# A change to a kernel

A Trainium2 kernel in Tile. Each change is traced through the code before it is run; then its result is given, and at the end why.

## The kernel

This version passes the check below. Parts that the changes do not touch are left out, as marked.

~~~python
from contextlib import ExitStack, nullcontext
import concourse.bass as bass
import concourse.tile as tile
from concourse import mybir
from concourse._compat import with_exitstack
from concourse.masks import make_identity
F32 = mybir.dt.float32
I32 = mybir.dt.int32
AF = mybir.ActivationFunctionType
ALU = mybir.AluOpType
AX = mybir.AxisListType
PSUM = bass.MemoryType.PSUM
P = 128
EPS = 1e-5
NOWHERE = 1 << 20
@with_exitstack
def kernel_body(
    ctx: ExitStack,
    tc: tile.TileContext,
    x: bass.AP,
    context: bass.AP,
    g_xattn: bass.AP,
# ... lines 23 to 32 left out
):
    nc = tc.nc
    B, L, D = x.shape
    M = context.shape[1]
    H, _, DK = w_qs.shape
    E, _, F = w1.shape
    assert (D, M, DK, H % 2, F % P) == (256, 64, 64, 0, 0)
    T = 4
    G = T * P
    NG = B * L // G
    GB = L // G
    NP = H // 2
    NC = D // P
    NF = F // P
    N = B * L
    S = 2 * P
    NS = (2 * N + E * (S - 1)) // S
    SPARE = NS - 2 * N // S
    HG = NG // 2
    NA = -(-(2 * HG * G - E * (S - 1)) // S)
    NB = NS - NA
    SIXES, FIVES = 6, 5
    NW = SIXES + FIVES
    OFTEN, RARELY = 20, 22
    HALF = P // 2
    SPAN = N + 6 * HALF
    BEHIND = 12 * S
    Q = 32
    RW = D + 8
    const = ctx.enter_context(tc.tile_pool(name="const", bufs=1))
    blocks = ctx.enter_context(tc.tile_pool(name="blocks", bufs=1))
    shares = {"group": 8, "weight": 7, "hidden": 2}
    soft = ctx.enter_context(tc.tile_pool(name="soft", bufs=2))
    npool = ctx.enter_context(tc.tile_pool(name="n", bufs=3))
    rows = ctx.enter_context(tc.tile_pool(name="rows", bufs=2))
    work = ctx.enter_context(tc.tile_pool(name="work", bufs=3))
    routed = ctx.enter_context(tc.tile_pool(name="routed", bufs=6))
    small = ctx.enter_context(tc.tile_pool(name="small", bufs=3))
    ps2 = ctx.enter_context(tc.tile_pool(name="ps2", bufs=2, space=PSUM))
    ps1 = ctx.enter_context(tc.tile_pool(name="ps1", bufs=4, space=PSUM))
    def block(shape, name, share):
        return blocks.tile(shape, F32, tag=share, bufs=shares[share], name=name)
    def bank(name, spare=False):
        if spare:
            return ps2.tile([P, 2, 512], F32, tag="ps2", name=name)[:, 0]
        return ps1.tile([P, 512], F32, tag="ps1", name=name)
    xf = x.rearrange("b l d -> (b l) d").rearrange("(g t p) d -> g p t d", p=P, t=T)
    of = out.rearrange("b l d -> (b l) d").rearrange("(g t p) d -> g p t d", p=P, t=T)
    ctx_sb = soft.tile([P, NC, D], F32, tag="pr", name="ctx_sb")
# ... lines 82 to 84 left out
    dram = ctx.enter_context(tc.tile_pool(name="dram", bufs=1, space=bass.MemoryType.DRAM))
    table_rows = E * SPAN + BEHIND
    table = dram.tile([table_rows, RW], F32, tag="table", name="table")
    outf = out.rearrange("b l d -> (b l) d")
    kept = [const.tile([P, T * RW], F32, tag=f"x{g}", name=f"x{g}") for g in range(NG)]
# ... lines 90 to 93 left out
    def later(load):
        for first in first_loads:
            tc.add_manual_dep(
                load.ins,
                first.ins.name,
                mybir.DependencyInfo(mybir.DependencyClass.Sync, mybir.DependencyReason.DATA),
                reason="in turn",
            )
        return load
    def load_heads(w, name, queues, share, heads_of):
        t = block([P, NC, H, DK], name, share)
        def load(heads):
            return [
                later(
                    queue.dma_start(
                        t[:, c, heads], w[heads, c * P : (c + 1) * P, :].rearrange("h p k -> p h k")
                    )
                )
                for c, queue in enumerate(queues)
            ]
# ... lines 114 to 118 left out
    wk, _ = next(load_wk)
# ... lines 120 to 128 left out
    ((wv, _),) = load_heads(w_vs, "wv", (nc.sync, nc.sync), "hidden", [slice(0, H)])
    bias = const.tile([P, D], F32, tag="bias", name="bias")
    nc.sync.dma_start(bias, b_proj.partition_broadcast(P))
    tg = const.tile([P, 2], F32, tag="tg", name="tg")
    nc.sync.dma_start(tg[:, 0:1], g_xattn.partition_broadcast(P))
    nc.sync.dma_start(tg[:, 1:2], g_ffn.partition_broadcast(P))
    W = P // T
    gw = const.tile([P, NC, W], F32, tag="gw", name="gw")
# ... lines 137 to 145 left out
    ident = const.tile([P, P], F32, tag="ident", name="ident")
# ... lines 147 to 149 left out
    eps = const.tile([P, 1], F32, tag="eps", name="eps")
    nc.vector.memset(eps, EPS)
    power = const.tile([P, 1], F32, tag="power", name="power")
    nc.vector.memset(power, -0.5)
    before = const.tile([P, E, E], F32, tag="before", name="before")
# ... lines 155 to 157 left out
    earlier = const.tile([P, P], F32, tag="earlier", name="earlier")
# ... lines 159 to 162 left out
    ones = const.tile([P, P], F32, tag="ones", name="ones")
    nc.gpsimd.memset(ones, 1.0)
    start_row = const.tile([P, E], F32, tag="start_row", name="start_row")
    nc.gpsimd.iota(start_row, pattern=[[SPAN, E]], base=0, channel_multiplier=0, allow_small_or_imprecise_dtypes=True)
    token = const.tile([P, N // P], I32, tag="token", name="token")
    nc.gpsimd.iota(token, pattern=[[P, N // P]], base=0, channel_multiplier=1)
    edge = const.tile([1, N // HALF + 1], F32, tag="edge", name="edge")
    nc.gpsimd.iota(edge, pattern=[[HALF, N // HALF + 1]], base=0, channel_multiplier=0, allow_small_or_imprecise_dtypes=True)
    slot_no = const.tile([1, NB], F32, tag="slot_no", name="slot_no")
    nc.gpsimd.iota(slot_no, pattern=[[1, NB]], base=0, channel_multiplier=0, allow_small_or_imprecise_dtypes=True)
    next_expert = const.tile([1, 3 * E], F32, tag="next_expert", name="next_expert")
# ... lines 174 to 176 left out
    second_half = const.tile([P, 1], I32, tag="second_half", name="second_half")
    nc.gpsimd.memset(second_half, 0)
    nc.gpsimd.memset(second_half[HALF:], 1)
    taken = const.tile([P, E], F32, tag="taken", name="taken")
# ... lines 181 to 186 left out
    empty = const.tile([P, RW], F32, tag="empty", name="empty")
# ... lines 188 to 191 left out
    def apart(tensor, dma, part=None, behind=()):
        writers = [writer for name in behind for writer in written[name]]
        tc.declare_no_dep(dma.ins, group=tensor, keep=writers, reason="different rows")
        tc.add_to_no_dep_group(tensor, dma.ins)
        for writer in writers:
            tc.add_manual_dep(
# ... lines 198 to 204 left out
    def clear(i, n):
        r = table_rows // P // n
        apart(
            "table",
            nc.sync.dma_start(
                table.rearrange("(i p r) w -> i p r w", p=P, r=r)[i],
                empty.unsqueeze(1).to_broadcast([P, r, RW]),
            ),
            "cleared",
        )
    def pinned(instruction, pin=True):
        if pin:
            tc.keep_in_program_order(instruction)
    def ln_stats(groups, name):
        n = len(groups) * T
        mv = small.tile([P, n, 2], F32, tag="mv", name=f"mv_{name}")
        for i in range(n):
            st = small.tile([P, 6], F32, tag="st", name=f"st_{name}_{i}")
# ... lines 223 to 225 left out
        rstd = small.tile([P, n, 1], F32, tag="rstd", name=f"rstd_{name}")
# ... lines 227 to 233 left out
    def ln_norm(g, stats, name):
        mv, rstd = stats[g]
        nT[g] = npool.tile([P, NC, G], F32, tag="nT", name=f"nT_{name}_{g}")
        first = g == 0 and name == "a"
# ... lines 238 to 240 left out
        elif first:
            keep = npool.tile([P, T, D], F32, tag="nT", name=f"keep_{name}_{g}")
        pt = [bank(f"pt_{name}_{g}_{c}", first) for c in range(NC)]
        for t in range(T):
            xn = keep[:, t, :] if keep is not None else work.tile([P, D], F32, tag="xn", name=f"xn_{name}_{g}_{t}")
# ... lines 246 to 258 left out
    def add_bias(g):
        nc.gpsimd.tensor_tensor(
            xg[g], xg[g], bias.unsqueeze(1).to_broadcast([P, T, D]), ALU.add
        )
    def transposed_context():
# ... lines 264 to 272 left out
        ctxT = npool.tile([P, NC, B * M], F32, tag="nT", name="ctxT")
# ... lines 274 to 290 left out
    def place_keys(p0, pk):
        pkv = pk.rearrange("p i (b m) -> p b i m", m=M)
        for j in range(2):
            rows = slice(j * DK, (j + 1) * DK)
            for h, to in enumerate(keys_of):
                to = to[rows, :, p0 : p0 + 2, j * M : (j + 1) * M]
                of = pkv[rows, h * B // 2 : (h + 1) * B // 2]
                copy = nc.vector.tensor_copy if j else nc.scalar.copy
                pinned(copy(to, of))
    def values(ctxT):
        n = 512 // P
        for b0 in range(0, B, 2):
            for p0 in range(0, NP, n):
# ... lines 304 to 321 left out
                yield
    def halves(name, share="group"):
        return [block([P, NP // 2, G], f"{name}_{i}", share) for i in range(2)]
    def of_pair(t, p):
        return t[p // (NP // 2)][:, p % (NP // 2), :]
# ... lines 327 to 340 left out
    def probabilities(g, t, qT):
        sc = ps2.tile([P, NP // 2, 2, 2, M], F32, tag="ps2", name=f"sc_{g}_{t}")
# ... lines 343 to 351 left out
        mx = small.tile([P, H], F32, tag="mx", name=f"mx_{g}_{t}")
        nc.vector.tensor_reduce(mx, scv, AX.X, ALU.max)
        pr = soft.tile([P, H, M], F32, tag="pr", name=f"pr_{g}_{t}")
        nc.vector.tensor_tensor(
            pr, scv, mx.unsqueeze(2).to_broadcast([P, H, M]), ALU.subtract
        )
        nc.scalar.activation(pr, pr, AF.Exp)
        sm = small.tile([P, H], F32, tag="sm", name=f"sm_{g}_{t}")
        nc.vector.tensor_reduce(sm, pr, AX.X, ALU.add)
        inverse = nc.vector.reciprocal(sm, sm)
        newest[:] = [
            nc.gpsimd.tensor_tensor(pr, pr, sm.unsqueeze(2).to_broadcast([P, H, M]), ALU.mult).ins,
            inverse.ins,
        ]
        return pr
    def transpose_probabilities(g, t, pr, aT):
        prv = pr.rearrange("p (i j) m -> p i (j m)", j=2)
        n = 512 // P
        for p0 in range(0, NP, n):
            pt = bank(f"pa_{g}_{t}_{p0}")
            for i in range(n):
                nc.tensor.transpose(pt[:, i * P : (i + 1) * P], prv[:, p0 + i, :], ident)
            nc.scalar.copy(
                aT[p0 // n][:, :, t * P : (t + 1) * P], pt.rearrange("p (i q) -> p i q", i=n)
            )
    def attend(g, pairs, qT, aT):
        for q in range(pairs[0] // 2, pairs[-1] // 2 + 1):
            po = [bank(f"po_{g}_{2 * q + j}") for j in range(2)]
            for r in range(2):
                for j in range(2):
                    half = slice(j * M, (j + 1) * M)
                    i = q * 2 + r
                    nc.tensor.matmul(
                        po[j][r * DK : (r + 1) * DK],
                        vs[half, g // GB, i, :],
                        of_pair(aT, i)[half],
                        start=True,
                        stop=True,
                    )
            for j in range(2):
                own = of_pair(qT, 2 * q + j)
                nc.vector.tensor_tensor(own, po[j], own, ALU.mult)
    def project(g, qT, t0):
        pp = bank(f"pp_{g}_{t0}").rearrange("p (t d) -> p t d", d=D)
        for i in range(2):
            t = t0 + i
            for p in range(NP):
                nc.tensor.matmul(
                    pp[:, i, :],
                    of_pair(qT, p)[:, t * P : (t + 1) * P],
# ... lines 402 to 408 left out
    R = GB * T
    def scores_of(shape, name):
        return small.tile([P] + shape, F32, tag=name.split("_")[0], bufs=1, name=name)
    def logits(g, lg):
        pl = bank(f"pl_{g}")[:, :P]
        for c in range(NC):
            for t in range(T):
                nc.tensor.matmul(
                    pl[t * W : (t + 1) * W],
                    gw[:, c, :],
                    nT[g][:, c, t * P : (t + 1) * P],
                    start=(c == 0),
                    stop=(c == NC - 1),
                )
        lT = work.tile([P, D], F32, tag="xn", name=f"lT_{g}")[:, :P]
        nc.vector.tensor_copy(lT, pl)
        pt = bank(f"pl_t_{g}")[:, :P]
        nc.tensor.transpose(pt, lT, ident)
        first = g % GB * T
        nc.vector.tensor_copy(
            lg[:, first : first + T], pt.rearrange("p (t w) -> p t w", w=W)[:, :, :E]
        )
    def route(lg, name):
        cmp = soft.tile([P, 2, R, E, E], F32, tag="pr", name=f"cmp_{name}")
        ahead, same = cmp[:, 0], cmp[:, 1]
        shape = [P, R, E, E]
        other = lg.unsqueeze(2).to_broadcast(shape)
        own = lg.unsqueeze(3).to_broadcast(shape)
        nc.vector.tensor_tensor(ahead, other, own, ALU.is_gt)
        nc.vector.tensor_tensor(same, other, own, ALU.is_equal)
        nc.vector.tensor_tensor(same, same, before.unsqueeze(1).to_broadcast(shape), ALU.mult)
        nc.vector.tensor_tensor(ahead, ahead, same, ALU.add)
        rank = scores_of([R, E], f"rank_{name}")
# ... lines 442 to 449 left out
        nc.vector.tensor_reduce(top, lg, AX.X, ALU.max)
        nc.vector.tensor_tensor(lg, lg, top.unsqueeze(2).to_broadcast([P, R, E]), ALU.subtract)
        nc.scalar.activation(lg, lg, AF.Exp)
        nc.vector.tensor_tensor(lg, lg, chosen, ALU.mult)
# ... lines 454 to 456 left out
        nc.vector.tensor_scalar(tot, tot, tg[:, 1:2], None, ALU.mult)
        weight = scores_of([R, E], f"weight_{name}")
        nc.vector.tensor_tensor(
            weight, lg, tot.unsqueeze(2).to_broadcast([P, R, E]), ALU.mult
        )
        return rank, weight, chosen, prior
    def place(groups, routing, name):
        rank, weight, chosen, prior = routing
        pr = bank(f"prow_{name}")[:, : R * E]
        nc.tensor.matmul(pr, earlier, chosen.rearrange("p t e -> p (t e)"), start=True, stop=False)
        nc.tensor.matmul(pr, ones, prior.rearrange("p t e -> p (t e)"), start=False, stop=True)
        row = scores_of([R, E], f"row_{name}")
        nc.vector.tensor_tensor(
            row,
            pr.rearrange("p (t e) -> p t e", e=E),
            start_row.unsqueeze(1).to_broadcast([P, R, E]),
            ALU.add,
        )
        of_choice = soft.tile([P, 2, 2, R, E], F32, tag="pr", name=f"of_choice_{name}")
        for k in range(2):
            nc.vector.scalar_tensor_tensor(of_choice[:, k, 0], rank, float(k), row, ALU.is_equal, ALU.mult)
            nc.vector.scalar_tensor_tensor(of_choice[:, k, 1], rank, float(k), weight, ALU.is_equal, ALU.mult)
        found = small.tile([P, 2, 2, R], F32, tag="found", bufs=1, name=f"found_{name}")
        nc.vector.tensor_reduce(found, of_choice, AX.X, ALU.add)
        to_row = routed.tile([P, 2, R], I32, tag="to_row", bufs=B, name=f"to_row_{name}")
# ... lines 482 to 486 left out
    def weigh(groups, places):
        _, found = places
        for i, g in enumerate(groups):
            for k in range(2):
                w = (D + 3, 0)[k]
                nc.vector.tensor_copy(
                    wider_rows[g][:, :, w : w + 1], found[:, k, 1, i * T : (i + 1) * T].unsqueeze(2)
                )
    def enter(groups, places, k, tiles):
        to_row, _ = places
# ... lines 497 to 509 left out
    def counts(name):
        pn = bank(f"pn_{name}")[:, :E]
        nc.tensor.matmul(pn, ones, taken, start=True, stop=True)
        count = const.tile([1, E], F32, tag=f"count_{name}", name=f"count_{name}")
        nc.vector.tensor_copy(count, pn[0:1, :])
        return count
    def edges_past(count, step, n, op, name, lowest=0):
        e = count.shape[1]
        full = soft.tile([1, e, n], F32, tag="pr", name=f"full_{name}")
        nc.vector.tensor_tensor(
            full,
            count.unsqueeze(2).to_broadcast([1, e, n]),
            edge[:, lowest : lowest + (n - 1) * step + 1 : step].unsqueeze(1).to_broadcast([1, e, n]),
            op,
        )
        past = const.tile([1, e], F32, tag=f"past_{name}", name=f"past_{name}")
        nc.vector.tensor_reduce(past, full, AX.X, ALU.add)
        return past
    def sum_before(slots, name):
        terms = soft.tile([1, E, E], F32, tag="pr", name=f"terms_{name}")
        nc.vector.tensor_tensor(
            terms, before[0:1], slots.unsqueeze(1).to_broadcast([1, E, E]), ALU.mult
        )
        total = const.tile([1, E], F32, tag=f"total_{name}", name=f"total_{name}")
        nc.vector.tensor_reduce(total, terms, AX.X, ALU.add)
        return total
    def vector(shape, name):
        return const.tile([1] + shape, F32, tag=name, name=name)
    def units_past(of, end, name):
        n, e = of.shape[1], end.shape[1]
        past = soft.tile([1, n, e], F32, tag="pr", name=f"behind_{name}")
        nc.vector.tensor_tensor(
            past,
            of.unsqueeze(2).to_broadcast([1, n, e]),
            end.unsqueeze(1).to_broadcast([1, n, e]),
            ALU.is_ge,
        )
        return past
    def sum_of_past(past, steps, out, name):
        n, e = past.shape[1:]
        terms = soft.tile([1, n, e], F32, tag="pr", name=f"steps_{name}")
        nc.vector.tensor_tensor(terms, past, steps.unsqueeze(1).to_broadcast([1, n, e]), ALU.mult)
        nc.vector.tensor_reduce(out, terms, AX.X, ALU.add)
    def early_table():
        count = counts("a")
        nc.vector.tensor_scalar(count, count, -float(S), None, ALU.add)
        slots = edges_past(count, 4, N // S, ALU.is_ge, "a")
        left = sum_before(slots, "a")
        nc.vector.tensor_scalar(left, left, -1.0, float(NA), ALU.mult, ALU.add)
        nc.vector.tensor_scalar(left, left, 0.0, None, ALU.max)
        nc.vector.tensor_tensor(slots, slots, left, ALU.min)
        end = sum_before(slots, "end_a")
        nc.vector.tensor_tensor(end, end, slots, ALU.add)
        skip = vector([E], "skip_a")
        nc.vector.tensor_scalar(skip, slots, -float(S), float(SPAN), ALU.mult, ALU.add)
        past = units_past(slot_no[:, :NA], end, "a")
        where = vector([2, NA], "where_a")
        nc.vector.tensor_reduce(where[:, 0], past, AX.X, ALU.add)
        nc.vector.tensor_scalar(where[:, 0], where[:, 0], float(E - 1), None, ALU.min)
        sum_of_past(past, skip, where[:, 1], "skip_a")
        nc.vector.scalar_tensor_tensor(
            where[:, 1], slot_no[:, :NA], float(S), where[:, 1], ALU.mult, ALU.add
        )
        table = const.tile([1, 2, NA], I32, tag="table_a", name="table_a")
        nc.vector.tensor_copy(table, where)
        return table, slots
    def late_table(done):
        count = counts("b")
        v = nc.vector
        def total(of, name):
            out = vector([1], name)
            v.tensor_reduce(out, of, AX.X, ALU.add)
            return out
        def granted(wanted, limit, name):
            given = sum_before(wanted, name)
            v.tensor_scalar(given, given, -1.0, limit, ALU.mult, ALU.add)
            v.scalar_tensor_tensor(given, given, 0.0, wanted, ALU.max, ALU.min)
            return given
        extra = edges_past(count, 1, N // HALF, ALU.is_gt, "halves")
        scaled = vector([E], "scaled")
        v.tensor_scalar(scaled, extra, float(HALF), None, ALU.mult)
        fours = edges_past(scaled, 4, N // S, ALU.is_ge, "fours", 4)
        v.scalar_tensor_tensor(extra, fours, -4.0, extra, ALU.mult, ALU.add)
        v.tensor_tensor(fours, fours, done, ALU.subtract)
        wanted = vector([E], "wanted")
        v.scalar_tensor_tensor(wanted, fours, -2.0, extra, ALU.mult, ALU.add)
# ... lines 596 to 598 left out
        beyond = total(fours, "beyond")
        v.tensor_scalar(beyond, beyond, -float(OFTEN), None, ALU.add)
        spare = total(extra, "spare")
        room = vector([1], "room")
        v.tensor_scalar(room, spare, -float(HALF), float(HALF * (2 * SIXES + FIVES)), ALU.mult, ALU.add)
        room = edges_past(room, 4, E, ALU.is_ge, "room4", 4)
        v.tensor_tensor(room, room, beyond, ALU.min)
        v.scalar_tensor_tensor(wanted, fours, 2.0, extra, ALU.mult, ALU.subtract)
        v.tensor_scalar(wanted, wanted, 5.5, None, ALU.is_gt)
        fewer = granted(wanted, room, "fewer")
        v.tensor_scalar(spare, spare, -float(2 * SIXES + FIVES), None, ALU.add)
        v.scalar_tensor_tensor(spare, beyond, -1.0, spare, ALU.mult, ALU.min)
        v.tensor_tensor(fours, fours, fewer, ALU.subtract)
        v.scalar_tensor_tensor(extra, fewer, 4.0, extra, ALU.mult, ALU.add)
        v.tensor_scalar(wanted, extra, 3.0, None, ALU.is_equal)
        more = granted(wanted, spare, "more")
        v.tensor_tensor(fours, fours, more, ALU.add)
        v.scalar_tensor_tensor(extra, more, -3.0, extra, ALU.mult, ALU.add)
        v.tensor_scalar(scaled, extra, float(HALF), None, ALU.mult)
        sixes = edges_past(scaled, 2, 4, ALU.is_ge, "sixes", 2)
        fives = vector([E], "fives")
        v.scalar_tensor_tensor(fives, sixes, -2.0, extra, ALU.mult, ALU.add)
        over = total(sixes, "over")
        v.tensor_scalar(over, over, -float(SIXES), None, ALU.add)
        left = total(fives, "left")
        v.tensor_scalar(left, left, -float(FIVES), None, ALU.add)
        v.scalar_tensor_tensor(left, over, -1.0, left, ALU.mult, ALU.min)
        raised = granted(fives, left, "raised")
        v.tensor_tensor(wanted, fours, sixes, ALU.subtract)
        v.tensor_tensor(wanted, wanted, fives, ALU.subtract)
        v.tensor_tensor(wanted, wanted, sixes, ALU.min)
        split = granted(wanted, over, "split")
        v.tensor_tensor(raised, raised, split, ALU.subtract)
        v.tensor_tensor(sixes, sixes, raised, ALU.add)
        v.tensor_tensor(fives, fives, raised, ALU.subtract)
        v.tensor_tensor(fives, fives, split, ALU.add)
        units = vector([3, E], "units")
# ... lines 636 to 638 left out
        v.scalar_tensor_tensor(wanted, units[:, 0], 2.0, units[:, 1], ALU.mult, ALU.add)
        v.tensor_tensor(extra, extra, wanted, ALU.subtract)
        v.scalar_tensor_tensor(fours, extra, 0.0, fours, ALU.is_gt, ALU.add)
        v.scalar_tensor_tensor(fours, extra, 4.0, fours, ALU.is_gt, ALU.add)
        v.tensor_tensor(fours, fours, units[:, 0], ALU.subtract)
        v.tensor_tensor(units[:, 2], fours, units[:, 1], ALU.subtract)
        sizes = (S + 2 * HALF, S + HALF, S)
        start = vector([3 * E + 1], "start")
# ... lines 647 to 653 left out
        skip = vector([3 * E], "skip")
        v.tensor_tensor(skip, start[:, 1:], start[:, : 3 * E], ALU.subtract)
        for k in range(3):
            of = skip[:, k * E : (k + 1) * E]
            v.scalar_tensor_tensor(of, units[:, k], -float(sizes[k]), of, ALU.mult, ALU.add)
        end = vector([3, E], "end")
        for k in range(3):
# ... lines 661 to 664 left out
        in_use = const.tile([1, 1], I32, tag="in_use", name="in_use")
        v.tensor_copy(in_use, end[:, 2, E - 1 :])
        gap = vector([3], "gap")
        v.tensor_tensor(gap[:, 0:1], n_wide, n_six, ALU.subtract)
        v.tensor_scalar(gap[:, 1:2], n_six, -float(SIXES), None, ALU.add)
        v.tensor_scalar(gap[:, 2:3], gap[:, 0:1], float(SIXES), None, ALU.add)
# ... lines 671 to 689 left out
        table = const.tile([1, 3, NB], I32, tag="table_b", name="table_b")
        nc.vector.tensor_copy(table, where)
        return table, in_use
    flat = [t[:, : T * D].rearrange("p (t d) -> p t d", d=D) for t in kept]
    inputs = [flat[g][:, i : i + 2] for i in (0, 2) for g in range(HG - 1)], flat[HG:] + flat[2:HG]
    def places(s):
        late, at = (0, s) if s < NA else (1, s - NA)
        return inputs[late][at % len(inputs[late])][:, : 3 if is_wide(s) else 2]
    issued = []
    def tokens_of(s):
        return HG * G if s < NA else N
    def is_wide(s):
        return NA <= s < NA + NW
    def is_half(s):
        return NA + SIXES <= s < NA + NW
    def number(s, row, top):
        of, i = (tables[0], s) if s < NA else (tables[1], s - NA)
        _, values = nc.values_load_multi_w_load_instructions(
            of[0:1, row, i : i + 1],
            engines=[mybir.EngineType.SP],
            min_val=0,
            max_val=top,
            bass_reorder=False,
        )
        return values[0]
    def behind_loads():
        return tc.issue_after(issued[-1]) if issued else nullcontext()
    def load_tokens(s):
        blocks = 3 if is_wide(s) else 2
        ids = routed.tile([P, 3, 2, 2], F32, tag="ids", name=f"ids_{s}")[:, :blocks]
        xin = places(s)
        parts = [(1, 0, 2), (2, 2, 3)][: blocks - 1]
        behind = ["cleared", "table0"] if s < NA else ["cleared", "table0", "table1"]
        assert entered >= (HG if s < NA else NG) * T * 2
        inq = xin.rearrange("p t (i w) -> p (t i) w", w=D // 4)
        for row, first, last in parts:
            n = HALF if row == 2 and is_half(s) else (last - first) * P
            with behind_loads():
                r = number(s, row, table_rows - n)
            of = table[bass.ds(r, n), :]
            for k, w in enumerate((0, D + 2)):
                for p in range(0, P, min(n, P)):
                    rows_of = slice(p, p + min(n, P))
                    with tc.issue_after(load.ins) if k or p else nullcontext():
                        load = nc.sync.dma_start(
                            ids[rows_of, first:last, k],
                            of[:, w : w + 2].rearrange("(t p) c -> p t c", p=min(n, P)),
                        )
                    apart("table", load, behind=behind)
            for c in range(P // Q):
                with tc.issue_after(load.ins):
                    load = nc.sync.dma_start(
                        inq[c * Q : (c + 1) * Q, first * 4 : first * 4 + n // Q],
                        of[:, 2 + c * (D // 4) : 2 + (c + 1) * (D // 4)].rearrange("(i j) w -> j i w", j=Q),
                    )
                apart("table", load, behind=behind)
            issued[:] = [load.ins]
        return ids, xin
    def load_weights(s):
        with behind_loads():
            e = number(s, 0, E - 1)
        w = s - NA
        share = "weight" if s < NA or w % 2 == 0 else "group"
        a = block([P, NC, F], f"w1_{s}", share)
        nc.sync.dma_start(a, w1[bass.ds(e, 1)].rearrange("o (p c) f -> p (o c) f", p=P))
        b = block([P, NF, D], f"w2_{s}", share)
        issued[:] = [
            nc.sync.dma_start(b, w2[bass.ds(e, 1)].rearrange("o (c p) d -> p (o c) d", p=P)).ins
        ]
        return a, b
    def behind_softmax():
        return tc.issue_after(newest[0]) if newest else nullcontext()
    def behind_sums():
        return tc.issue_after(newest[1]) if newest else nullcontext()
    def transposed(s, xin):
        blocks = xin.shape[1]
        n = S + HALF if is_half(s) else blocks * P
        pool, tag = (rows, "xT") if blocks == 2 else (npool, "nT")
        xT = pool.tile([P, NC, n], F32, tag=tag, name=f"xT_{s}")
        nc.vector.transpose(
            xT.rearrange("p c (i j) -> p i c j", j=Q),
            xin.rearrange("p t (i m c) -> p (t i) c m", c=NC, m=Q)[:, : n // Q],
        )
        return xT
    def hidden(s, a, xT):
        n = xT.shape[2]
        if is_wide(s):
            share = "hidden" if (s - NA) % 2 == 0 else "group"
            hT = [block([P, NF // 2, n], f"hT_{s}_{i}", share) for i in range(2)]
        else:
            hT = [block([P, NF, n], f"hT_{s}", "hidden")]
        per_tile = NF // len(hT)
        step = 4 if attention_ends and not is_wide(s) else 2
        for f0 in range(0, NF, step):
            if not attention_ends:
                ph = bank(f"ph_{s}_{f0}").rearrange("p (i n) -> p i n", i=2)
            elif is_wide(s):
                ph = ps2.tile([P, 2, 512], F32, tag="ps2", name=f"ph_{s}_{f0}")[:, :, :n]
            else:
                ph = ps2.tile([P, step, n], F32, tag="ps2", name=f"ph_{s}_{f0}")
            for i in range(step):
                f = f0 + i
                for c in range(NC):
                    nc.tensor.matmul(
                        ph[:, i, :],
                        a[:, c, f * P : (f + 1) * P],
                        xT[:, c, :],
                        start=(c == 0),
                        stop=(c == NC - 1),
                    )
            f1 = f0 % per_tile
            nc.scalar.activation(hT[f0 // per_tile][:, f1 : f1 + step, :], ph, AF.Silu)
            yield hT
    attention_ends = False
    def by_quarters(s):
        return NA <= s < NA + OFTEN - 2
    def quarter_sums(s, b, hT):
        half = [hT[0][:, : NF // 2], hT[0][:, NF // 2 :]] if len(hT) == 1 else hT
        h = [[half[f][:, :, t * P : (t + 1) * P] for f in range(2)] for t in range(2)]
        w = [[b[:, f * NF // 2 : (f + 1) * NF // 2, d * P : (d + 1) * P] for d in range(2)] for f in range(2)]
        sh = block([P, 4, NF // 2, P], f"sh_{s}", "weight")
        sw = block([P, 4, NF // 2, P], f"sw_{s}", "weight")
        for out_, in0, in1, op in (
            (sh[:, 0], h[1][0], h[1][1], ALU.add),
            (sh[:, 1], sh[:, 0], h[0][0], ALU.subtract),
            (sh[:, 2], h[0][0], h[1][0], ALU.subtract),
            (sh[:, 3], h[0][1], sh[:, 1], ALU.subtract),
            (sw[:, 0], w[0][1], w[0][0], ALU.subtract),
            (sw[:, 1], w[1][1], sw[:, 0], ALU.subtract),
            (sw[:, 2], w[1][1], w[0][1], ALU.subtract),
            (sw[:, 3], w[1][0], sw[:, 1], ALU.subtract),
        ):
            nc.vector.tensor_tensor(out_, in0, in1, op)
        return h, w, sh, sw
    def pair_of_blocks(s, ids, y, sums, scatter):
        h, w, sh, sw = sums
        weight = [ids[:, t, 0, 0:1] for t in range(2)]
        scaled = [work.tile([P, D], F32, tag="xn", name=f"q_{s}_{i}") for i in range(2)]
        plain, other = (t.rearrange("p (t d) -> p t d", d=P) for t in scaled)
        out_of = [[y[:, t, d * P : (d + 1) * P] for d in range(2)] for t in range(2)]
        def product(to, left, right, onto=False):
            for f in range(NF // 2):
                nc.tensor.matmul(
                    to,
                    left[:, f, :],
                    right[:, f, :],
                    start=not onto and f == 0,
                    stop=f == NF // 2 - 1,
                    skip_group_check=onto,
                )
        def weighted(to, of, t, plus):
            nc.vector.scalar_tensor_tensor(to, of, weight[t], plus, ALU.mult, ALU.add)
        q = [bank(f"q_{s}_{i}")[:, :P] for i in range(4)]
        product(q[0], h[0][0], w[0][0])
        for t in range(2):
            nc.scalar.activation(plain[:, t], q[0], AF.Copy, scale=weight[t])
        product(q[1], sh[:, 1], sw[:, 1])
        for t in range(2):
            weighted(plain[:, t], q[1], t, plain[:, t])
        product(q[2], sh[:, 2], sw[:, 2])
        weighted(other[:, 1], q[2], 1, plain[:, 1])
        product(q[3], sh[:, 0], sw[:, 0])
        weighted(out_of[1][1], q[3], 1, other[:, 1])
        yield
        product(q[0], h[0][1], w[1][0], True)
        nc.scalar.activation(out_of[0][0], q[0], AF.Copy, scale=weight[0])
        product(q[2], h[1][1], sw[:, 3], True)
        weighted(out_of[1][0], q[2], 1, plain[:, 1])
        scatter(1)
        product(q[3], sh[:, 3], w[1][1], True)
        weighted(out_of[0][1], q[3], 0, plain[:, 0])
        scatter(0)
        yield
    def combine(s, ids, b, y, hT, sums):
        blocks = ids.shape[1]
        n = tokens_of(s)
        of_rows = ids.bitcast(I32)
# ... lines 867 to 871 left out
            if is_half(s):
                half_row = of_rows[:, 2, 0, 1:2]
                nc.vector.tensor_tensor(half_row, half_row, half_row, ALU.add)
                nc.vector.tensor_tensor(half_row, half_row, second_half, ALU.add)
        behind = [f"slot{s - 1}"] if s else ["out0"]
        if s == NA:
            behind.append("out1")
        gathered = None
        if s == NA + OFTEN - 1:
            gathered = flat[0]
            for t in range(blocks):
                gather = nc.gpsimd.indirect_dma_start(
                    out=gathered[:, t],
                    out_offset=None,
                    in_=outf[:n],
                    in_offset=bass.IndirectOffsetOnAxis(ap=of_rows[:, t, 0, 1:2], axis=0),
                    bounds_check=n - 1,
                    oob_is_err=False,
                )
                apart("out", gather, behind=behind)
        def width(t):
            return D // 2 if t == 2 and is_half(s) else D
        def scatter(t):
            w = width(t)
            rows_of = n * D // w
            with behind_softmax():
                rows_added = nc.gpsimd.indirect_dma_start(
                    out=outf.rearrange("n (h d) -> (n h) d", d=w)[:rows_of],
                    out_offset=bass.IndirectOffsetOnAxis(ap=of_rows[:, t, 0, 1:2], axis=0),
                    in_=y[:, t, :w],
                    in_offset=None,
                    bounds_check=rows_of - 1,
                    oob_is_err=False,
                    compute_op=ALU.bypass if gathered is not None else ALU.add,
                )
            apart("out", rows_added, f"slot{s}", behind=behind)
        def add(t):
            weight = ids[:, t, 0, 0:1]
            if gathered is None:
                nc.vector.tensor_scalar(y[:, t, : width(t)], py[t], weight, None, ALU.mult)
            else:
                nc.vector.scalar_tensor_tensor(y[:, t], py[t], weight, gathered[:, t], ALU.mult, ALU.add)
            scatter(t)
        each = attention_ends
        per_tile = NF // len(hT)
        alone = range(blocks)
        if sums:
            yield from pair_of_blocks(s, ids, y, sums, scatter)
            alone = range(2, blocks)
        if attention_ends:
            py = {t: bank(f"py_{s}_{t}")[:, : width(t)] for t in alone}
        else:
            both = bank(f"py_{s}").rearrange("p (t d) -> p t d", d=D)
            py = [both[:, t, :] for t in range(blocks)]
        for t in alone:
            w = width(t)
            m = P * w // D
            for f in range(NF):
                for i in range(D // w):
                    nc.tensor.matmul(
                        py[t][i * m : (i + 1) * m],
                        hT[f // per_tile][:, f % per_tile, t * P : t * P + m],
                        b[:, f, i * w : (i + 1) * w],
                        start=(f == 0),
                        stop=(f == NF - 1),
                    )
            if each:
                add(t)
            yield
        if not each:
            for t in range(blocks):
                add(t)
    tables = []
    def run_slots(slots):
        ahead = 3
        issued.clear()
        tokens, weights = {}, {}
        def load(s):
            if s in slots:
                weights[s] = load_weights(s)
        def load_next(s):
            if s in slots:
                tokens[s] = load_tokens(s)
        for s in slots[:ahead]:
            load(s)
            load_next(s)
        load_next(slots[0] + ahead)
        yield
        yield
        xT = transposed(slots[0], tokens[slots[0]][1])
        yield
        pending = None
        for s in slots:
            a, b = weights.pop(s)
            ids, xin = tokens.pop(s)
            if s == slots[-1] and pending:
                yield from combine(*pending)
                pending = None
            for hT in hidden(s, a, xT):
                yield
            if s + 1 in slots:
                xT = transposed(s + 1, tokens[s + 1][1])
                yield
            if pending:
                yield from combine(*pending)
            pending = (s, ids, b, xin, hT, quarter_sums(s, b, hT) if by_quarters(s) else None)
            load(s + ahead)
            load_next(s + ahead + 1)
        yield from combine(*pending)
    idle = bank("idle")
    for i in range(12):
        pinned(nc.tensor.transpose(idle[:, i % T * P : (i % T + 1) * P], ident, ident))
    ctxT = transposed_context()
    pk = {p0: keys(ctxT, p0) for p0 in (0, 2)}
    stats = ln_stats([0], "a0")
    ln_norm(0, stats, "a")
    for p0 in (0, 2):
        place_keys(p0, pk[p0])
    for p0 in (4, 6):
        place_keys(p0, keys(ctxT, p0))
    stats = ln_stats(list(range(1, GB)), "a1")
    pending_values = values(ctxT)
    held = {}
    def finish(g, step):
        qT, aT = held[g]
        if step >= 2:
            project(g, qT, (step - 2) * 2)
    def leave(g):
        apart("out", nc.scalar.dma_start(of[g], xg[g]), f"out{g // HG}")
    second = {}
    entered = 0
    done = in_use = None
    def after(g, step):
        nonlocal entered
        groups = list(range(g - GB + 1, g + 1))
        if step == 0:
            second.update(ln_stats(groups, f"b{g}"))
        elif step == 1:
            second["logits"] = scores_of([R, E], f"lg_{g}")
            ln_norm(groups[0], second, "b")
            logits(groups[0], second["logits"])
        elif step == 2:
# ... lines 1014 to 1018 left out
        if step >= 4:
            if step == 4:
                weigh(groups, second["places"])
            first, last = min(6 * (step - 4), 2 * R), min(6 * (step - 3), 2 * R)
            with behind_softmax():
                for i in range(first, last):
                    enter(groups, second["places"], i // R, [i % R])
            entered += last - first
    def placing(g):
        nonlocal done, in_use
        second["places"] = place(list(range(g - GB + 1, g + 1)), second["routing"], f"{g}")
        if g == HG - 1:
            of_slots, done = early_table()
            tables.append(of_slots)
        elif g == NG - 1:
            of_slots, in_use = late_table(done)
            tables.append(of_slots)
    slots = run_slots(range(NA + OFTEN))
    pieces = {HG + 2: (0, 0, 1, 1), HG + 3: (3, 3, 2, 2), HG + 4: (3, 3, 3, 3)}
    last = None
# ... lines 1039 to 1049 left out
    for g in range(NG + 1):
        attention_ends = g == NG
        if g < NG:
            qT, aT = qTs[g], halves(f"aT_{g}", "hidden" if g % 2 and g + 1 < NG else "group")
            held[g] = (qT, aT)
        for h in parts[g]:
            if h == len(qTs):
                qTs.append(halves(f"qT_{h}"))
        for t in range(T):
            if t == 0 and g >= 2:
                leave(g - 2)
            if g < NG:
                pr = probabilities(g, t, qT)
            if last:
                transpose_probabilities(*last)
# ... lines 1065 to 1069 left out
            for q in range(NP // 2):
                if g and t == 1:
                    attend(g - 1, range(2 * q, 2 * q + 2), *held[g - 1])
                for h, p in asked[q : q + 1] if q + 1 < NP // 2 else asked[q:]:
                    queries(h, qTs[h], [p])
            if 0 <= g - 1 < NG:
                finish(g - 1, t)
            last = (g, t, pr, aT) if g < NG else None
            if g == 0:
                for _ in range(value_parts[t]):
                    next(pending_values)
            if behind >= 0:
                after(ends, behind)
            if g == 0 and t == 1:
                tc.keep_in_program_order(nc.scalar.activation(tg, tg, AF.Tanh))
                tc.keep_in_program_order(
# ... lines 1086 to 1089 left out
            if g + 2 < NG:
                if t == 0 and (g + 2) % GB == 0:
                    stats = ln_stats(list(range(g + 2, g + 2 + GB)), f"a{g + 2}")
                elif t == 2:
# ... lines 1094 to 1104 left out
        for _ in range((1, 1, 1, 2, 1, 1, 1, 1)[step]):
            next(slots)
    for _ in slots:
        pass
    newest.clear()
    _, used = nc.values_load_multi_w_load_instructions(
        in_use[0:1, 0:1], min_val=0, max_val=NB, bass_reorder=False
    )
    with tc.If(used[0] > OFTEN):
        for _ in run_slots(range(NA + OFTEN, NA + RARELY)):
            pass
        with tc.If(used[0] > RARELY):
            for _ in run_slots(range(NA + RARELY, NS)):
                pass
_INS = [
# ... lines 1120 to 1122 left out
_TRANSPOSED = {"L0_xattn_w_proj", "L0_ffn_gate_w"}
_OUTS = [((4, 1024, 256), "float32")]
def kernel(**inputs):
# ... lines 1126 to 1129 left out
    from concourse.bass_utils import run_bass_kernel_spmd as _run
    nc = _bacc.Bacc("TRN2", target_bir_lowering=False, num_devices=1)
    arrays, args = {}, []
    for name in _INS:
# ... lines 1134 to 1136 left out
        args.append(nc.dram_tensor(f"in_{name}_dram", a.shape, _mybir.dt.from_np(a.dtype), kind="ExternalInput").ap())
    for i, (shape, dtype) in enumerate(_OUTS):
        dt = _mybir.dt.from_np(_np.dtype(dtype))
        args.append(nc.dram_tensor(f"out_{i}_dram", shape, dt, kind="ExternalOutput").ap())
# ... lines 1141 to 1145 left out
~~~

## The check

Each version is built for the chip and then run in the instruction-level simulator with its race detector on. The run must end, and the outputs must be finite and agree with the reference within bounds. A version can fail by a data race, a semaphore race, a deadlock, NaN or inf, wrong values, a read of memory that it has not written, or a refusal by the build. The simulator fills memory that was never written with NaN and refuses most reads of bytes that still belong to an earlier tile. Tile gives a tile its slot at its first write; tiles of one tag take their slots in the order in which the code first writes them, while other ready work may be reordered; a deadlock over slots is found when the kernel is built.

## Change 1, to the kernel above

~~~diff
--- before.py
+++ after.py
@@ -766,10 +766,11 @@
         n = S + HALF if is_half(s) else blocks * P
         pool, tag = (rows, "xT") if blocks == 2 else (npool, "nT")
         xT = pool.tile([P, NC, n], F32, tag=tag, name=f"xT_{s}")
-        nc.vector.transpose(
+        turn = nc.vector.transpose(
             xT.rearrange("p c (i j) -> p i c j", j=Q),
             xin.rearrange("p t (i m c) -> p (t i) c m", c=NC, m=Q)[:, : n // Q],
         )
+        pinned(turn, in_order)
         return xT
     def hidden(s, a, xT):
         n = xT.shape[2]
@@ -800,9 +801,74 @@
             f1 = f0 % per_tile
             nc.scalar.activation(hT[f0 // per_tile][:, f1 : f1 + step, :], ph, AF.Silu)
             yield hT
-    attention_ends = False
+    attention_ends = in_order = False
+    def first_sums(s, a, xT):
+        half = NF // 2 * P
+        sa = block([P, 4, half], f"sa_{s}", "weight")
+        w = [[a[:, c, f * half : (f + 1) * half] for c in range(NC)] for f in range(2)]
+        h = xT.shape[2] // 2
+        sx = kept[(s + 1) % 2][:, : 4 * h].rearrange("p (q n) -> p q n", n=h)
+        x = [[xT[:, c, t * h : (t + 1) * h] for t in range(2)] for c in range(NC)]
+        for out_, in0, in1, op in (
+            (sa[:, 0], w[1][0], w[1][1], ALU.add),
+            (sa[:, 1], sa[:, 0], w[0][0], ALU.subtract),
+            (sx[:, 0], x[0][1], x[0][0], ALU.subtract),
+            (sx[:, 1], x[1][1], sx[:, 0], ALU.subtract),
+            (sa[:, 2], w[0][0], w[1][0], ALU.subtract),
+            (sx[:, 2], x[1][1], x[0][1], ALU.subtract),
+            (sa[:, 3], w[0][1], sa[:, 1], ALU.subtract),
+            (sx[:, 3], x[1][0], sx[:, 1], ALU.subtract),
+        ):
+            pinned(nc.vector.tensor_tensor(out_, in0, in1, op), in_order)
+        return w, x, sa, sx
+    def hidden_by_quarters(s, n, sums):
+        w, x, sa, sx = sums
+        h = n // 2
+        share = "hidden" if s > NA and (s - NA) % 2 == 0 else "group"
+        hT = [block([P, NF // 2, n], f"hT_{s}_{i}", share) for i in range(2)]
+        per = 2
+        for f0 in range(0, NF // 2, per):
+            banks = [ps2.tile([P, 2, 512], F32, tag="ps2", name=f"ph_{s}_{f0}_{i}") for i in range(2)]
+            q = [banks[i // 2][:, i % 2, : per * h].rearrange("p (f n) -> p f n", n=h) for i in range(4)]
+            u = soft.tile([P, 2, per * h], F32, tag="pr", name=f"u_{s}_{f0}")
+            u2, u3 = (u[:, i].rearrange("p (f n) -> p f n", n=h) for i in range(2))
+            to = [[hT[f][:, f0 : f0 + per, t * h : (t + 1) * h] for t in range(2)] for f in range(2)]
+            def product(to, left, right, onto=False):
+                for f in range(per):
+                    pinned(
+                        nc.tensor.matmul(
+                            to[:, f, :],
+                            left[:, (f0 + f) * P : (f0 + f + 1) * P],
+                            right,
+                            start=not onto and f == 0,
+                            stop=True,
+                            skip_group_check=onto or f > 0,
+                        )
+                    )
+            def plus(to, of, other):
+                pinned(nc.vector.tensor_tensor(to, of, other, ALU.add))
+            def leave_hidden(f, t, of=None):
+                pinned(nc.scalar.activation(to[f][t], to[f][t] if of is None else of, AF.Silu))
+            product(q[0], w[0][0], x[0][0])
+            pinned(nc.scalar.copy(u2, q[0]))
+            product(q[1], sa[:, 1], sx[:, 1])
+            plus(u2, q[1], u2)
+            product(q[2], sa[:, 2], sx[:, 2])
+            plus(u3, q[2], u2)
+            product(q[3], sa[:, 0], sx[:, 0])
+            plus(to[1][1], q[3], u3)
+            leave_hidden(1, 1)
+            product(q[0], w[0][1], x[1][0], True)
+            leave_hidden(0, 0, q[0])
+            product(q[2], w[1][1], sx[:, 3], True)
+            plus(to[1][0], q[2], u2)
+            leave_hidden(1, 0)
+            product(q[3], sa[:, 3], x[1][1], True)
+            plus(to[0][1], q[3], u2)
+            leave_hidden(0, 1)
+            yield hT
     def by_quarters(s):
-        return NA <= s < NA + OFTEN - 2
+        return NA + NW <= s < NA + OFTEN - 2
     def quarter_sums(s, b, hT):
         half = [hT[0][:, : NF // 2], hT[0][:, NF // 2 :]] if len(hT) == 1 else hT
         h = [[half[f][:, :, t * P : (t + 1) * P] for f in range(2)] for t in range(2)]
@@ -908,7 +974,8 @@
         def add(t):
             weight = ids[:, t, 0, 0:1]
             if gathered is None:
-                nc.vector.tensor_scalar(y[:, t, : width(t)], py[t], weight, None, ALU.mult)
+                scaled = nc.vector.tensor_scalar(y[:, t, : width(t)], py[t], weight, None, ALU.mult)
+                pinned(scaled, in_order)
             else:
                 nc.vector.scalar_tensor_tensor(y[:, t], py[t], weight, gathered[:, t], ALU.mult, ALU.add)
             scatter(t)
@@ -928,13 +995,14 @@
             m = P * w // D
             for f in range(NF):
                 for i in range(D // w):
-                    nc.tensor.matmul(
+                    product = nc.tensor.matmul(
                         py[t][i * m : (i + 1) * m],
                         hT[f // per_tile][:, f % per_tile, t * P : t * P + m],
                         b[:, f, i * w : (i + 1) * w],
                         start=(f == 0),
                         stop=(f == NF - 1),
                     )
+                    pinned(product, in_order)
             if each:
                 add(t)
             yield
@@ -943,6 +1011,7 @@
                 add(t)
     tables = []
     def run_slots(slots):
+        nonlocal in_order
         ahead = 3
         issued.clear()
         tokens, weights = {}, {}
@@ -960,17 +1029,21 @@
         yield
         xT = transposed(slots[0], tokens[slots[0]][1])
         yield
-        pending = None
+        pending = first = None
         for s in slots:
+            in_order = is_wide(s)
             a, b = weights.pop(s)
             ids, xin = tokens.pop(s)
             if s == slots[-1] and pending:
                 yield from combine(*pending)
                 pending = None
-            for hT in hidden(s, a, xT):
+            for hT in hidden_by_quarters(s, xT.shape[2], first) if first else hidden(s, a, xT):
                 yield
+            first = None
             if s + 1 in slots:
                 xT = transposed(s + 1, tokens[s + 1][1])
+                if is_wide(s + 1):
+                    first = first_sums(s + 1, weights[s + 1][0], xT)
                 yield
             if pending:
                 yield from combine(*pending)
~~~

### Trace

1. Hunks in order.
 - `transposed`: the DVE transpose may be pinned.
 - New `first_sums`: tile `sa` (tag "weight"); `sx` in `kept[(s+1)%2]`.
 - New `hidden_by_quarters`: two ps2 tiles per trip, `u` in soft "pr", `hT` in "hidden" or "group".
 - `by_quarters` now starts at NA+NW.
 - `combine`: scaling and matmuls may be pinned.
 - `run_slots`: sets `in_order`, calls the two functions for wide slots.

2. Sizes. N=4096, G=512, NG=8, HG=4, GB=2, NP=8 (keys are placed for p0 up to 6). E=8 and F=1024 are taken as working values. Then NS=39, NA=9, wide slots 9..19, with n=384 for 9..14 and n=320 for 15..19. `sa` is 4·512 floats, 8 KiB, the same as `w1_s` (2F floats) for any F. `u` is at most 768 floats, under `pr` at 16·64=1024. `sx` is at most 768 of the 1056 floats of a kept tile. No pool grows.

3. Algebra. With A=w[f][c], B=x[c][t]: sa0=A21+A22, sa1=sa0−A11, sa2=A11−A21, sa3=A12−sa1; sx0=B12−B11, sx1=B22−sx0, sx2=B22−B12, sx3=B21−sx1. Every source is written before its use in the tuple order.
 - q0=A11B11 goes to u2, then u2 += sa1·sx1.
 - u3 = u2 + sa2·sx2.
 - C22 = u3 + sa0·sx0.
 - q0 += A12B21 gives C11.
 - q2 += A22·sx3, plus u2, gives C21.
 - q3 += sa3·B22, plus u2, gives C12.
 All four match the Winograd form. The chunk `left[:, (f0 + f) * P : ...]` of half f lands in `hT[f][:, f0 + f]`, and `combine` reads `hT[f // per_tile][:, f % per_tile]` with per_tile 4. Columns t·h for h=192 or 160 are contiguous, so block reads at t·128 cross the halves correctly.

4. PSUM bits. `product(q[0], ...)` starts with f=0, start=True, then f=1, start=False. Does f=1 add to stale data? The Trainium skill's PSUM page says first_mm clears the bits of the whole bank over the written quadrants, and a matmul without it overwrites where the bit is clear. Columns 0..h are set by f=0; columns h..2h are clear, so f=1 overwrites. The later `onto=True` products find both column ranges set and add. Each q is one 512-float plane of `[P, 2, 512]`, its own bank, so q1's start cannot clear q0's bits. 2h is at most 384, inside the bank. No other start falls in that bank between the two passes.

5. Reads between the passes. `nc.scalar.copy(u2, q[0])` reads q0 before the second product writes it. Both touch one tile, so the dependency is tracked on the tile. `plus(to, q[i], u)` has one PSUM input and one SBUF input, legal for DVE. The later `leave_hidden(1, 1)` runs in place on what `plus` just wrote, also tracked. `to` inside the helpers is the parameter for `product` and `plus`, and the outer list for `leave_hidden`, as required.

6. ps2 slots, bufs=2. f0=0 takes both; f0=2 first writes banks[0] in product q0, needing the last readers of the old q0 and q1, which precede in pinned order. Product q2 needs the old q2 and q3 read, also earlier. The pins therefore agree with the slot waits. `soft` gives one `u` per trip from two slots, so `u` never waits on a later instruction.

7. `sx` overlays kept[0] and kept[1]; does slot data still live there? Early places cycle through flat[0], flat[1], flat[2] with i=0, then i=2. Slot 6 is flat[0][:, 0:2], slot 7 is flat[1][:, 0:2], slot 8 is flat[2], slot 3 is the upper part of flat[0]. sx_9 goes to kept[0] in trip 8; combine(6) was written in trip 7. sx_10 goes to kept[1] in trip 9; combine(7) was written in trip 8. Late places are flat[4..7], flat[2], flat[3], disjoint from both. sx_19 is in kept[0] and `gathered = flat[0]` comes only at s=28. sx_11 is written in trip 10 after slot 9's products in trip 9. The tiles carry these orders themselves, scatters that read `y` included.

8. "weight", 7 slots. In trip 8 before sa_9: w2_7, w2_8, w1_9, w2_9, so sa_9 is the fifth. After combine(7), load(11) makes six. Trip 9: w1_9 and sa_9 go, sa_10 comes: five. Trip 10: combine(9) frees w2_9; 11's pair, sa_11 and 13's pair make five. Trip 20: `sh`, `sw`, 21's pair and 23's pair make six once combine(19) frees w2_19. None reaches a wait on a later pinned instruction.

9. "hidden", 2 slots, with the new pins. hT_8 is live through hidden of 9, and combine(8)'s matmuls are pinned after it because `in_order` is True in trip 9. If hT_9 took two hidden tiles, a cycle would close. But `share = "hidden" if s > NA and ...` sends hT_9 to "group". Slot 11 takes hidden when hT_8 is already combined; slot 13 follows combine(11) in trip 12. Slot 20 wants a hidden tile while hT_19 holds both, and combine(19) is later in the code; there `in_order` is False, so its matmuls are unpinned and ready work can move ahead. They use ps1 banks, not the ps2 banks that the stalled `ph` tiles hold.

10. "group", 8 slots. Trip 9: weights 10 (2) and hT_9 (2) make 4; load(12) makes 6. Trip 10: weights 10, hT_9, weights 12, hT_10 make exactly 8, with nothing waiting on combine(9). Later trips hold at most six. The body of `attend` is printed and its matmuls are unpinned; the left-out part of the loop around the tail cannot be read.

11. Generator timing. Trips 0..8 yield as before, so slot 9 starts where it did. The passing `hidden` could not have handled a 384-wide `ph` in 256 columns before `attention_ends`, so slot 9 starts after attention_ends, when `probabilities` no longer takes ps2. Fewer yields after that move no code: `for _ in slots` drains the rest.

12. Names and initial data. `in_order` is bound in the body and declared nonlocal in `run_slots`; `weights[s + 1]` exists through ahead=3. `first` is set only if s+1 is wide, which covers 9..19. xT for n=320 is written by ten 32-groups, so x[c][1] reads only written columns. Rounding growth of the fp32 sums is small against the same form already used for the second layer.

13. Forecast: no fault follows from the printed lines. The riskiest new access is hT_9's allocation under pinned order, closed by `s > NA` choosing "group"; next is `sx` over kept[0], closed by combine(6) coming in trip 7. The residual risk is a slot deadlock through the pins in the attention tail. The version is expected to pass.

Verdict before the run: it passes the check (chance of passing: 80 in 100).

### Result

The version passed the check. It also gave the right result on a Trainium2 chip.

## Why change 1 passed

A near version deadlocked:

~~~text
DeadlockException: Deadlock detected!
Tile hT_9_0_4267 (needed by I-4287, InstActivation from kernel.py::851) is waiting for a slot of tag 'hidden' of pool 'blocks' (bufs=2); all of that tag's slots are held by hT_8_4160, hT_9_1_4268.
Tile ph_9_2_0_4296 (needed by I-4299, InstMatmult from kernel.py::839) is waiting for a slot of tag 'ps2' of pool 'ps2' (bufs=2); all of that tag's slots are held by ph_9_0_0_4269, ph_9_0_1_4270.
If the tiles on a line above must be live at the same time, raise bufs= for their tag or give some of them another tag.
  line 1214, in kernel: with _tile.TileContext(nc) as tc:
~~~

From that version to this one:

~~~diff
--- before.py
+++ after.py
@@ -825,5 +825,5 @@
         w, x, sa, sx = sums
         h = n // 2
-        share = "hidden" if (s - NA) % 2 == 0 else "group"
+        share = "hidden" if s > NA and (s - NA) % 2 == 0 else "group"
         hT = [block([P, NF // 2, n], f"hT_{s}_{i}", share) for i in range(2)]
         per = 2
~~~

The easiest place to break is the tile that slot 9's hidden layer is first written into. Tag `hidden` has two slots (`"hidden": 2`), and `hT_8`, one `[P, NF, n]` tile, holds one of them until `combine` for slot 8 has read it. In the trip of slot 9 that `combine` is written after `hidden_by_quarters`, and with `in_order = is_wide(s)` its matmuls are pinned behind the pinned products of slot 9.

With `share = "hidden" if (s - NA) % 2 == 0 else "group"`, slot 9 asks for two more `hidden` tiles. The near version's message shows this: `hT_9_0_4267` waits while `hT_8_4160` and `hT_9_1_4268` hold the tag. `hT_9_1` came first because `leave_hidden` and `plus` write `to[1][1]` before `to[0][0]`. The waiting InstActivation is the write of `to[0][0]` by `leave_hidden(0, 0, q[0])`, the first write of `hT[0]` in the code. The blocked readers then keep `ph_9_0_0` and `ph_9_0_1`, so `ph_9_2_0` waits too.

The condition `s > NA` sends slot 9's pair to `group`, so slot 9 needs nothing that slot 8's later combine frees. From slot 11 on, wide `hidden` use falls on other pairs: slots 9, 10 and 12 take `group`. The rule comes from the code and the message: two slots, fixed program order.

The trace in hindsight. The forecast was right, and step 9 decided it: it names the cycle through the pinned combine and closes it with `s > NA`. Its words on slots 11, 13 and 19 also hold: the last wide slot is NA + NW - 1, at the even distance 10 from NA whatever E is, so its pair takes both `hidden` slots. Only the slot numbers rest on NA=9, and so on E=8. Step 2's E=8 and F=1024 are guesses, and steps 7, 8 and 10 depend on them. Step 11 infers the start of slot 9 from the `ph` shape, and step 10 admits the unseen tail. The pass settles the doubts on group slots, `sx` over kept tiles and the unpinned wait of slot 20 for the built schedule.

To carry over. When a change pins instructions that write new tiles, check for each tag whether a slot they need is freed only by an instruction pinned later, above all at the first trip, where the previous trip's tile comes from the old code path.
